# A change to a kernel

A Trainium2 kernel in raw Bass. Each change is traced through the code before it is run; then its result is given, and at the end why.

## The inputs

From the reference program:

~~~python
kernel_name = 'mk_vit_tower_d2_tok_img512_r4_bbe458'
~~~

The reference program's inputs, by name, type and shape:

~~~text
x: float32 [128, 3, 224, 224]
L0_tok_W: float32 [128, 2352]
L0_tok_b: float32 [128]
L0_tok_class_token: float32 [1, 128]
L0_tok_pos_embed: float32 [65, 128]
L0_attn_Wqkv: float32 [128, 1536]
L0_attn_bqkv: float32 [1536]
L0_attn_Wout: float32 [512, 128]
L0_attn_bout: float32 [128]
L0_attn_alphas_raw: float32 [3, 8]
L0_ffn_router_w: float32 [64, 128]
L0_ffn_w1: float32 [512, 128]
L0_ffn_b1: float32 [512]
L0_ffn_w2: float32 [128, 512]
L0_ffn_b2: float32 [128]
L1_attn_W_qkv: float32 [128, 2048]
L1_attn_W_out: float32 [1024, 128]
L1_attn_b_out: float32 [128]
L1_ffn_gate_w: float32 [128, 8]
L1_ffn_gate_b: float32 [8]
L1_ffn_w1: float32 [8, 128, 256]
L1_ffn_b1: float32 [8, 256]
L1_ffn_w2: float32 [8, 256, 128]
L1_ffn_b2: float32 [8, 128]
~~~

## The kernel

This version passes the check below. Parts that the changes do not touch are left out, as marked.

~~~python
import concourse.bass as bass
from concourse import mybir
from contextlib import ExitStack
FP32 = mybir.dt.float32
U32 = mybir.dt.uint32
BF16 = mybir.dt.bfloat16
ALU = mybir.AluOpType
ACT = mybir.ActivationFunctionType
AX = mybir.AxisListType
P = 128
D = 128
GRID = 8
# ... lines 13 to 18 left out
H, DH = 8, 64
INNER = H * DH
CH = INNER // P
# ... lines 22 to 66 left out
def patch_embed(nc, images, x_main, x_tail, h, ps, w_src, w_tok, b_tok, pos, cls, own_loads, later_loads, consts):
    n = CHUNK_IMAGES * PATCHES
    chunks = images // CHUNK_IMAGES
# ... lines 70 to 73 left out
    with ctx:
# ... lines 75 to 86 left out
        def _(act):
            for dst, src in own_loads:
                act.dma_start(dst, src).then_inc(own_loaded, 16)
            act.wait_ge(own_loaded, 16 * len(own_loads))
            act.wait_ge(tok_ps, 4)
            for dst, src in later_loads:
                act.dma_start(dst, src).then_inc(later_loaded, 16)
# ... lines 94 to 171 left out
        def _(dve):
# ... lines 173 to 175 left out
            nc.vector.tensor_scalar(hv[:, :, 0], pos[:, 0:1].to_broadcast([P, images]), cls[:, 0:1],
# ... lines 177 to 193 left out
def layer_norm(nc, tag, tokens, h, xn, ps, center_w, mean_w, spread_w, loads=(), fold=None):
# ... lines 195 to 202 left out
    with ctx:
# ... lines 204 to 221 left out
        if loads:
            loaded = sem(f"weights_in_{tag}")
            @block.sync
            def _(sp):
                for dst, src in loads:
                    sp.dma_start(dst, src).then_inc(loaded, 16)
# ... lines 228 to 341 left out
        self.before, self.all_ones = before, all_ones
# ... lines 343 to 349 left out
class Pace:
    def __init__(self, g, unroll, j, fixed, pairs):
        self.g, self.s, self.h = g, g * unroll + j, g * (unroll // 2) + j // 2
        self.j, self.even, self.fixed, self.pairs = j, j % 2 == 0, fixed, pairs
        self.edge = fixed and (g < 2 or self.s >= pairs)
# ... lines 355 to 357 left out
def paced(eng, pairs, depth, step, unroll=4):
# ... lines 359 to 374 left out
def attention(nc, tag, images, h, xn, ps, ident, w_qkv, w_out, w_out_sw, b_out, b_q, b_k, w_cls, alphas,
              w_dist, dist, dist_pair, mean_w, route=None, blocks=None):
    masked = alphas is not None
    pairs, quads = images // 2, images // 4
    assert pairs % 4 == 0
    lag_r = 6 if masked else 4
# ... lines 381 to 385 left out
    with ctx:
# ... lines 387 to 389 left out
        dv = sb(f"dv_{tag}", [P, 4, 2, CH, DH])
# ... lines 391 to 397 left out
        u_cls = sb(f"cls_out_{tag}", [P, images])
        if masked:
            v_raw = sb(f"v_raw_{tag}", [P, 2, 2, CH, DH])
# ... lines 401 to 407 left out
        else:
            wv = sb(f"dist_values_{tag}", [P, 4, D])
            s_row = sb(f"dist_sum_{tag}", [P, SEQ])
            u_dist = sb(f"cls_dist_{tag}", [P, images])
# ... lines 412 to 466 left out
            ahead = sb("rows_ahead_m", [P, 1])
            starts = sb("lower_starts_m", [P, E1 - 2])
            over = sb("lower_over_m", [P, E1 - 2])
            b_low = sb("block_lower_m", [P, 1])
            b_tri = sb("block_slope_m", [P, 2])
            b_high = sb("block_higher_m", [P, 1])
            b_base = sb("block_base_m", [P, 1])
            cols = sb("block_columns_m", [P, 3])
        def s(name):
            return sem(f"{name}_{tag}")
        cq_zero, cq_done = s("cq_zero"), s("cq_done")
        cls_ps, cls_sb = s("cls_ps"), s("cls_sb")
        xs_copied = s("xs_copied")
        qk_ps, qk_sb = s("qk_ps"), s("qk_sb")
        v_ps, v_sb, dv_done = s("v_ps"), s("v_sb"), s("dv_done")
        s_ps, max_done, below_done, exp_done = s("s_ps"), s("max_done"), s("below_done"), s("exp_done")
        sum_done, inv_done, norm_done = s("sum_done"), s("inv_done"), s("norm_done")
        t_ps, t_sb, tc_ps, tc_sb = s("t_ps"), s("t_sb"), s("tc_ps"), s("tc_sb")
        r_ps, r_sb = s("r_ps"), s("r_sb")
        o_ps, o_added, h_done = s("o_ps"), s("o_added"), s("h_done")
        if masked:
            low_done, keep_done, kept_done = s("low_done"), s("keep_done"), s("kept_done")
            va_done, dsum_done = s("va_done"), s("dsum_done")
            p_ps = [s(f"p{n}_ps") for n in range(2)]
            c_done = [s(f"c{n}_done") for n in range(2)]
        else:
            w_ps, w_sb = s("w_ps"), s("w_sb")
            extra_done = s("extra_done")
        if route:
            consts, diag_clear, diag_in = sem("consts_m"), sem("diag_clear_m"), sem("diag_in_m")
            gate_ps, gate_sb = sem("gate_ps_m"), sem("gate_sb_m")
            turned_ps, fifth_ps, rank_ps = sem("turned_ps_m"), sem("fifth_ps_m"), sem("rank_ps_m")
            wtt_ps, b2_ps = sem("wT_ps_m"), sem("b2_ps_m")
            turned_sb, ranks_sb, wtt_sb, b2_sb = sem("turned_sb_m"), sem("ranks_sb_m"), sem("wT_sb_m"), sem("b2_sb_m")
            stats_done, moments_done = sem("stats_m_s"), sem("moments_m_s")
            shift_done = sem("shift_m_s")
            log_done, rstd_done, scaled_done = sem("log_variance_m_s"), sem("rstd_m_s"), sem("scaled_logit_m_s")
            gap_done, eg_done, chosen_done, wt_done = (sem("gap_done_m"), sem("eg_done_m"), sem("chosen_m_s"),
                                                       sem("wt_done_m"))
            carry_done, slot_done, x_rows, added = (sem("carry_m_s"), sem("slot_m_s"), sem("x_rows_m"),
                                                    sem("rows_done_m"))
            sent = [sem(f"sent_m{i}") for i in range(2)]
            chain, pool_waited, dve_waited = sem("chain_m"), sem("pool_waited_m"), sem("dve_waited_m")
            cols_done, table_ps, table_done = sem("columns_m_s"), sem("table_ps_m"), sem("table_m_s")
# ... lines 511 to 517 stand in the diff
        def e_of(t):
            return e[:, 0 if masked else t.j % 2]
        def kept_of(t):
            return kept[:, :, :, :] if masked else e_of(t)
        def upto(eng, sm, value, most):
            if isinstance(value, int):
                value = min(value, most)
                if value <= 0:
                    return
            eng.wait_ge(sm, value)
        def score():
            return ps[:, 0:2, 0:CH * SEQ].rearrange("p b (c k) -> p b c k", k=SEQ)
        def cls_score():
            return ps[:, 0, CH * SEQ:(CH + 1) * SEQ]
        def over_keys(t, n=SEQ):
            return t.unsqueeze(3).to_broadcast([P, 2, CH, n])
        def columns(t, even):
            return t.rearrange("p b c k -> p (b c) k")[:, 0:2 * CH + 1] if even else t[:, :, 0:CH]
        def flat(t):
            return t.rearrange("p i c d -> p (i c d)")
        def cls_columns(t):
            return t[:, :].rearrange("p (i t) -> p i t", t=SEQ)[:, :, 0]
        RANK_COL = 2 * (D + E1)
        PER_LOOP = 2 * 18
        WHOLE = 1.5 * 2 ** 23
        def batch(t, lag):
            if t.fixed:
                k = t.s // 4 - lag
                return (k, k % 2) if 0 <= k < route.batches else None
            return 2 * t.g + (t.j // 4 - lag), (t.j // 4 - lag) % 2
        def turned_at(i, width=D + E1):
            first = P if i == 4 else (i % 2) * (D + E1)
            return ps[:, 6, first:first + width]
        def ranks_at(n):
            return ps[:, 6, RANK_COL:RANK_COL + n * PAIRS].rearrange("p (t e) -> p t e", e=PAIRS)
        def biases_at(i):
            return ps[:, 7, 0:D] if i == 4 else ps[:, 6, i * D:(i + 1) * D]
        if route:
            @block.sync
            def _(sp):
                sp.wait_ge(diag_clear, 1)
                for i in range(TM):
                    sp.dma_start(b2_diag[i * E1:(i + 1) * E1, i * D:(i + 1) * D], route.b2).then_inc(diag_in, 16)
                sp.wait_ge(diag_in, 16 * TM)
# ... lines 562 to 567 left out
        def _(pool):
# ... lines 569 to 610 left out
            def add_cls(t):
                quad = t.h - (4 if masked else 3)
                hq = h[:, bass.ds(quad * QUAD, QUAD)].rearrange("p (i t) -> p i t", t=SEQ)
                if masked:
                    sl = (t.j // 2) % 2
                    upto(pool, o_added, quad + 1, quads)
                    nc.gpsimd.tensor_tensor(hq, hq, z[:, sl, :].unsqueeze(2).to_broadcast([P, 4, SEQ]), ALU.add)\
                        .then_inc(h_done, 1)
                else:
# ... lines 620 to 625 left out
                    upto(pool, extra_done, 2 * quad + 1, 2 * quads)
# ... lines 627 to 629 left out
                    upto(pool, extra_done, 2 * quad + 2, 2 * quads)
                    upto(pool, o_added, quad + 1, quads)
                    nc.gpsimd.tensor_tensor(hq, hq, extra[:, sl, 1], ALU.add).then_inc(h_done, 1)
            def step(t):
# ... lines 634 to 641 left out
                if masked and t.has(5):
                    upto(pool, c_done[0], t.s - 4, pairs)
                    upto(pool, r_ps, t.s - 6, pairs)
                    nc.gpsimd.tensor_tensor(flat(dsum[:, (t.j - 5) % 2]), flat(dv[:, (t.j - 5) % 4]),
                                            flat(dc[0][:, (t.j - 5) % 2]), ALU.add).then_inc(dsum_done, 1)
                if t.even != masked and t.has(depth):
# ... lines 648 to 650 left out
                if masked and t.has(3):
                    upto(pool, v_sb, t.s - 2, pairs)
                    upto(pool, c_done[0], t.s - 4, pairs)
                    nc.gpsimd.tensor_tensor(va[0][:, (t.j - 3) % 2], v_raw[:, (t.j - 3) % 2], by_alpha(1),
                                            ALU.mult).then_inc(va_done, 1)
                if masked and t.has(2):
# ... lines 657 to 659 left out
                    nc.gpsimd.tensor_tensor(columns(kept, t.even), columns(e_of(t), t.even),
                                            columns(keep, t.even), ALU.mult).then_inc(kept_done, 1)
                if masked and t.has(3):
                    upto(pool, c_done[1], t.s - 6, pairs)
                    nc.gpsimd.tensor_tensor(va[1][:, (t.j - 3) % 4], v_raw[:, (t.j - 3) % 2], by_alpha(0),
                                            ALU.mult).then_inc(va_done, 1)
                if t.has(2):
# ... lines 667 to 673 left out
                    if t.even:
                        upto(pool, tc_ps, t.h - 1, quads)
# ... lines 676 to 678 left out
                    if t.even:
# ... lines 680 to 694 left out
        def _(act):
# ... lines 696 to 698 left out
            nc.scalar.activation(u_cls[:, :], ps[:, 2, 0:images], ACT.Identity, bias=b_out[:, 0:1])\
                .then_inc(cls_sb, 1)
            if not masked:
                nc.scalar.activation(u_dist[:, :], ps[:, 2, images:2 * images], ACT.Copy).then_inc(cls_sb, 1)
                nc.scalar.activation(s_row[:, :], ps[:, 2, 2 * images:2 * images + SEQ], ACT.Copy,
                                     scale=float(D)).then_inc(cls_sb, 1)
            if route:
                act.wait_ge(consts, 5 + E1 - 1)
                nc.scalar.activation(turn_w[:, 0:P], ident[:, :], ACT.Copy).then_inc(gate_sb, 1)
                act.wait_ge(gate_ps, 1)
                nc.scalar.activation(turn_w[:, P:P + E1], ps[:, 3, 0:E1], ACT.Copy).then_inc(gate_sb, 1)
            def qk_out(t, i):
                if not t.has(0):
                    return
                c = i + (0 if t.even else CH)
                upto(act, qk_ps, 4 * t.s + i + 1, 4 * pairs)
                bias = b_q if t.even else b_k
                nc.scalar.activation(qk[:, (t.j // 2) % 2, c, :], ps[:, QK_BANK[i], 0:QUAD],
                                     ACT.Identity if bias is not None else ACT.Copy,
                                     bias=bias[:, i:i + 1] if bias is not None else 0.0,
                                     scale=-1.0 if t.even else 1.0).then_inc(qk_sb, 1)
            def product_out(t, i):
                if not t.has(lag_r):
                    return
                upto(act, r_ps, t.s - lag_r + 1, pairs)
                k = (t.j - lag_r) % 4
                at = (k % 2, i) if masked else (i, k % 2)
                nc.scalar.activation(
                    res_t[:, k // 2, :, at[0], at[1], :],
                    ps[:, R_BANK[i], 0:CH * SEQ].rearrange("p (c q) -> p c q", q=SEQ), ACT.Copy).then_inc(r_sb, 1)
            def cls_queries(t):
                act.wait_ge(cq_zero, 1)
                upto(act, qk_sb, 4 * t.s + 4, 4 * pairs)
                upto(act, s_ps, t.s - 3, pairs)
                sl = (t.j // 2) % 2
                for b in range(2):
                    rows = slice(b * DH, (b + 1) * DH)
                    last = nc.scalar.activation(
                        cq[rows, sl, :].rearrange("p (c x) -> p c x", c=CH)[:, :, 0:4 * QH]
                        .rearrange("p c (i q) -> p c i q", q=QH)[:, :, :, b],
                        qk[rows, sl, 0:CH, :].rearrange("p c (i t) -> p c i t", t=SEQ)[:, :, :, 0], ACT.Copy)
                last.then_inc(cq_done, 1)
            def values_out(t):
                if not t.has(2):
                    return
                upto(act, v_ps, t.s - 1, pairs)
                if masked:
                    upto(act, va_done, 2 * t.s - 6, 2 * pairs)
                    nc.scalar.activation(flat(v_raw[:, t.j % 2]), ps[:, V_BANK, :], ACT.Copy).then_inc(v_sb, 1)
                else:
                    nc.scalar.activation(flat(dv[:, (t.j - 2) % 4]), ps[:, V_BANK, :], ACT.Copy)\
                        .then_inc(v_sb, 1)
# ... lines 751 to 760 stand in the diff
                if masked or not t.has(2):
                    return
                upto(act, w_ps, t.s - 1, pairs)
                nc.scalar.activation(wv[:, (t.j - 2) % 4, :], ps[:, W_BANK, 0:D], ACT.Copy).then_inc(w_sb, 1)
            def cls_probs_out(t):
                if t.even or not t.has(3):
                    return
                k = (t.j - 3) % 4
                upto(act, tc_ps, t.h, quads)
                nc.scalar.activation(
                    pt[:, k:k + 2, :, :, 0].rearrange("p s c i -> p s i c"),
                    ps[:, C_BANK, SUM:SUM + 16].rearrange("p (s i c) -> p s i c", s=2, i=2), ACT.Copy)\
                    .then_inc(tc_sb, 1)
            def copy_turned(t, half):
                if (at := batch(t, 2)) is None:
                    return
                k, par = at
                upto(act, turned_ps, 2 * k + half + 1, 2 * route.batches)
                upto(act, added, k - 1, route.batches)
                if half:
                    upto(act, rank_ps, k, route.batches)
                nc.scalar.activation(
                    turned[:, par, 2 * half:2 * half + 2, :],
                    ps[:, 6, 0:2 * (D + E1)].rearrange("p (t d) -> p t d", d=D + E1), ACT.Copy)\
                    .then_inc(turned_sb, 1)
            def copy_fifth(t):
                if (at := batch(t, 2)) is None or route.size(at[0]) == route.BATCH:
                    return
                act.wait_ge(fifth_ps, 1)
                nc.scalar.activation(turned[:, at[1], 4, :], turned_at(4), ACT.Copy).then_inc(turned_sb, 1)
            def copy_ranks(t):
                if (at := batch(t, 3)) is None:
                    return
                k, par = at
                n = route.size(k) + 1
                upto(act, rank_ps, k + 1, route.batches)
                upto(act, carry_done, k, route.batches)
                nc.scalar.activation(ranks[:, 0:n, :], ranks_at(n), ACT.Copy).then_inc(ranks_sb, 1)
            def copy_weights(t):
                if (at := batch(t, 3)) is None:
                    return
                k, par = at
                n = route.size(k) * E1
                upto(act, wtt_ps, k + 1, route.batches)
# ... lines 805 to 807 left out
                nc.scalar.activation(wtt[0:n, :], ps[0:n, 6, 0:P], ACT.Copy).then_inc(wtt_sb, 1)
# ... lines 809 to 818 left out
            def copy_biases(t):
# ... lines 820 to 824 left out
                if route.size(k) > route.BATCH:
                    nc.scalar.activation(rows[:, par, 4, D:2 * D], biases_at(4), ACT.Copy)
                nc.scalar.activation(rows[:, par, 0:4, D:2 * D],
                                     ps[:, 6, :].rearrange("p (t d) -> p t d", d=D), ACT.Copy).then_inc(b2_sb, 1)
            def empty_bank(t):
                ends = t.fixed and t.s >= pairs
                if t.j % 4 == 0:
                    copy_turned(t, 0)
                    if ends:
                        normalise_rows(t)
                elif t.j % 4 == 1:
                    copy_turned(t, 1)
                    copy_ranks(t)
                    if not ends:
                        normalise_rows(t)
                elif t.j % 4 == 2:
                    copy_weights(t)
                    copy_fifth(t)
                else:
                    copy_biases(t)
            def deviations(t):
                if (at := batch(t, 2)) is None:
                    return
                k, par = at
                n = route.size(k)
                upto(act, moments_done, k + 1, route.batches)
                nc.scalar.activation(log_var[:, 0:n], moments[:, par, 0:n, 1], ACT.Ln, bias=eps[:, 0:1])\
                    .then_inc(log_done, 1)
                upto(act, log_done, k + 1, route.batches)
                upto(act, x_rows, k - 1, route.batches)
                upto(act, shift_done, k - 1, route.batches)
                nc.scalar.activation(rstd[:, par, 0:n], log_var[:, 0:n], ACT.Exp, scale=-0.5).then_inc(rstd_done, 1)
            def exp_gaps(t):
                if (at := batch(t, 3)) is None:
                    return
                k, par = at
                upto(act, gap_done, k + 1, route.batches)
                n = route.size(k)
                nc.scalar.activation(eg[:, 0:n], gap[:, 0:n], ACT.Exp).then_inc(eg_done, 1)
            def exps(t):
                if not t.has(2):
                    return
                upto(act, below_done, t.s - 1, pairs)
                nc.scalar.activation(columns(e_of(t), t.even), columns(e_of(t), t.even), ACT.Exp, scale=-SCALE)\
# ... lines 869 to 883 stand in the diff
                    values_out(t)
                    qk_out(t, 0)
                    exps(t)
                    if route and t.j % 4 == 0:
                        exp_gaps(t)
                    if route and t.j % 4 == 3:
                        deviations(t)
                    cls_probs_out(t)
                    qk_out(t, 1)
                    dist_out(t)
                    qk_out(t, 2)
                    qk_out(t, 3)
                scaled_values_out(t)
                if t.even and t.has(0):
                    cls_queries(t)
                if route:
                    empty_bank(t)
            paced(act, pairs, whole_depth, step, unroll)
            if route:
                act.wait_ge(table_done, 1)
                blocks.scalar(act)
        @block.vector
        def _(dve):
            def order_out(t, n):
                lag = 4 + n
                if not masked or not t.has(lag):
                    return
                upto(dve, p_ps[n], t.s - lag + 1, pairs)
                upto(dve, va_done, 2 * (t.s - lag) + 1 + n, 2 * pairs)
                if n == 0:
                    upto(dve, dsum_done, t.s - 5, pairs)
                nc.vector.tensor_tensor(flat(dc[n][:, (t.j - lag) % 2]), ps[:, 2 + n, :],
                                        flat(va[n][:, (t.j - lag) % (2 + 2 * n)]), ALU.add).then_inc(c_done[n], 1)
            def probs_out(t):
                if not t.has(3):
                    return
                upto(dve, t_ps, t.s - 2, pairs)
                k = (t.j - 3) % 4
                src = ps[:, T_BANK, :].rearrange("p (c i q) -> p (c i) q", c=CH, i=2)
                out = pt[:, k].rearrange("p c i q -> p (c i) q")
                if masked:
                    upto(dve, tc_sb, t.h - (1 if t.even else 0), quads)
                    nc.vector.tensor_tensor(out[:, :, 1:SEQ], src, out[:, :, 0:1].to_broadcast([P, 2 * CH, PATCHES]),
                                            ALU.subtract).then_inc(t_sb, 1)
                else:
                    nc.vector.tensor_copy(out[:, :, 1:SEQ], src).then_inc(t_sb, 1)
            def add_out(t):
                if t.even == masked or not t.has(depth):
                    return
                quad = t.h - (4 if masked else 3)
                upto(dve, o_ps, quad + 1, quads)
                hq = h[:, bass.ds(quad * QUAD, QUAD)].rearrange("p (n i t) -> p n i t", n=2, i=2)
                oq = ps[:, O_BANK, O_COL:O_COL + QUAD]
                if masked:
                    oq = oq.rearrange("p (i t) -> p i t", t=SEQ)
                    hq = hq.rearrange("p n i t -> p (n i) t")
                    upto(dve, h_done, quad - 1, quads)
# ... lines 941 to 945 left out
                nc.vector.tensor_tensor(hq, oq, hq, ALU.add).then_inc(o_added, 1)
# ... lines 947 to 1134 left out
            def step(t):
# ... lines 1136 to 1141 left out
                if t.has(2):
                    upto(dve, s_ps, t.s - 1, pairs)
                    last = nc.vector.tensor_reduce(neg_max[:, :, 0:CH], score(), AX.X, ALU.min)
                    if t.even:
# ... lines 1146 to 1154 left out
                    if t.even:
# ... lines 1156 to 1158 left out
                    if masked:
# ... lines 1160 to 1162 left out
                        if t.even:
                            last = nc.vector.max(low8[:, 0, CH, :], cls_score())
                        last.then_inc(low_done, 1)
                if t.has(2) and masked:
# ... lines 1167 to 1169 left out
                    if t.even:
# ... lines 1171 to 1177 left out
                if t.has(2):
                    upto(dve, kept_done if masked else exp_done, t.s - 1, pairs)
                    if t.even:
# ... lines 1181 to 1184 left out
                    nc.vector.tensor_reduce(sums, columns(kept_of(t), t.even), AX.X, ALU.add).then_inc(sum_done, 1)
# ... lines 1186 to 1205 left out
                find_blocks()
                blocks.vector(dve)
        @block.tensor
        def _(pe):
            last = nc.tensor.matmul(ps[:, 2, 0:images], w_cls[:, :], cls_columns(xn), start=True, stop=True)
            if not masked:
                nc.tensor.matmul(ps[:, 2, images:2 * images], w_dist[:, :], cls_columns(xn), start=True, stop=True)
                last = nc.tensor.matmul(ps[:, 2, 2 * images:2 * images + SEQ], mean_w[0:SEQ, :], dist[0:SEQ, :],
                                        start=True, stop=True)
            last.then_inc(cls_ps, 1)
            if route:
                nc.tensor.matmul(ps[:, 3, 0:E1], route.center_w, route.gate, start=True, stop=True).then_inc(gate_ps, 1)
            pe.wait_ge(cls_sb, 1 if masked else 3)
            if route:
                pe.wait_ge(gate_sb, 2)
                pe.wait_ge(diag_in, 16 * TM)
            def scores(t):
                if not t.has(2):
                    return
                if t.even:
                    upto(pe, qk_sb, 4 * t.s, 4 * pairs)
                    upto(pe, cq_done, t.h, quads)
                upto(pe, keep_done if masked else below_done, t.s - 2, pairs)
                sl, first = (t.j - 2) // 2 % 2, 0 if t.even else 2
                if t.even:
                    for c in range(CH):
                        for i in range(4):
                            nc.tensor.matmul(ps[i * QH:(i + 1) * QH, 0, CH * SEQ:(CH + 1) * SEQ],
                                             cq[:, sl, (c * 4 + i) * QH:(c * 4 + i + 1) * QH],
                                             qk[:, sl, CH + c, i * SEQ:(i + 1) * SEQ],
                                             start=(c == 0), stop=(c == CH - 1))
                for c in range(CH):
                    for i in range(2):
                        for b in range(2):
                            rows = slice(b * DH, (b + 1) * DH)
                            t0 = (first + i) * SEQ
                            last = nc.tensor.matmul(
                                ps[i * PATCHES:(i + 1) * PATCHES, b, c * SEQ:(c + 1) * SEQ],
                                qk[rows, sl, c, t0 + 1:t0 + SEQ], qk[rows, sl, CH + c, t0:t0 + SEQ],
                                start=True, stop=True)
                last.then_inc(s_ps, 1)
            def project_qk(t, i):
                if not t.has(0):
                    return
# ... lines 1250 to 1259 stand in the diff
                nc.tensor.matmul(ps[:, QK_BANK[i], 0:QUAD], w_qkv[:, c * P:(c + 1) * P],
                                 xn[:, t.h * QUAD:(t.h + 1) * QUAD], start=True, stop=True).then_inc(qk_ps, 1)
            def last_product(t):
                if not t.has(lag_r):
                    return
                k = (t.j - lag_r) % 4
                upto(pe, v_sb, t.s - 3, pairs)
                upto(pe, t_sb, t.s - 3, pairs)
                upto(pe, tc_sb, t.h - 1, quads)
                if t.edge:
                    upto(pe, r_sb, 2 * (t.s - lag_r), images)
                for c in range(CH):
                    for i in range(2):
                        for b in range(2):
                            rows, half = slice(b * DH, (b + 1) * DH), b ^ i
                            last = nc.tensor.matmul(
                                ps[half * DH:(half + 1) * DH, R_BANK[i], c * SEQ:(c + 1) * SEQ],
# ... lines 1277 to 1282 stand in the diff
                upto(pe, c_done[1], t.s - 5, pairs)
                upto(pe, dsum_done, t.s - 5, pairs)
                if t.edge:
                    upto(pe, r_sb, 2 * (t.s - lag_r), images)
                def order(n, i, c):
                    lag = 4 + n
                    k = (t.j - lag) % 4
                    values = dv[:, k] if n == 0 else dc[0][:, (t.j - lag) % 2]
                    col = (i * CH + c) * DH
                    for b in range(2):
                        rows = slice(b * DH, (b + 1) * DH)
                        last = nc.tensor.matmul(ps[rows, 2 + n, col:col + DH], pt[rows, k, c, i, 1:SEQ],
                                                values[rows, i, c, :], start=True, stop=True)
                    if i == 1 and c == CH - 1:
                        last.then_inc(p_ps[n], 1)
                def crossed(values, i, c, cols, first):
                    k = (t.j - 6) % 4
                    for b in range(2):
                        rows, other = slice(b * DH, (b + 1) * DH), slice((1 - b) * DH, (2 - b) * DH)
                        last = nc.tensor.matmul(ps[other, R_BANK[i], c * SEQ:c * SEQ + cols],
                                                values[rows, (t.j - 6) % 2, i, c, :], pt[rows, k, c, i, 0:cols],
                                                start=first, stop=not first)
                    if i == 1 and c == CH - 1 and not first:
                        last.then_inc(r_ps, 1)
                for c in range(CH):
                    for i in range(2):
                        if t.has(4):
                            order(0, i, c)
                        if t.has(6):
                            crossed(dc[1], i, c, SEQ, True)
                    for i in range(2):
                        if t.has(5):
                            order(1, i, c)
                        if t.has(6):
                            crossed(dsum, i, c, 1, False)
            def project_v(t):
# ... lines 1319 to 1330 stand in the diff
                heads = w_qkv[:, 2 * INNER:3 * INNER].rearrange("p (c b d) -> p b c d", c=CH, b=2)
                for i in range(2):
                    for b in range(2):
                        last = nc.tensor.matmul(
                            ps[b * DH:(b + 1) * DH, V_BANK, i * CH * DH:(i + 1) * CH * DH]
                            .rearrange("p (c d) -> p c d", c=CH),
                            xs[:, k, i * PATCHES:(i + 1) * PATCHES], heads[:, b], start=True, stop=True)
                last.then_inc(v_ps, 1)
            def transpose_cls(t):
# ... lines 1340 to 1348 stand in the diff
                    last = nc.tensor.matmul(
                        ps[b * DH:(b + 1) * DH, C_BANK, SUM:SUM + 16].rearrange("p (i c) -> p i c", i=4),
                        prob[:, 0, H, :], pick[:, :, :, b], start=True, stop=True)
                last.then_inc(tc_ps, 1)
            def transpose_probs(t):
# ... lines 1354 to 1364 stand in the diff
                                               ident[:, :])
                last.then_inc(t_ps, 1)
            def project_dist(t):
                if masked or not t.has(2):
                    return
                upto(pe, w_sb, t.s - 2, pairs)
                if t.even:
                    upto(pe, o_added, t.h - 2, quads)
                nc.tensor.matmul(ps[:, W_BANK, 0:D], xs[:, (t.j - 2) % 4, :], w_dist[:, :], start=True, stop=True)\
                    .then_inc(w_ps, 1)
            def project_out(t):
                if t.even != masked or not t.has(depth - 1):
# ... lines 1377 to 1383 stand in the diff
                if t.edge:
                    upto(pe, o_added, t.h - (4 if masked else 2), quads)
                sl = (t.j // 2) % 2
                half = QUAD // 2
                if masked:
                    for c in range(CH):
                        last = nc.tensor.matmul(ps[:, O_BANK, O_COL:O_COL + QUAD], w_out_sw[:, c, :],
                                                res_t[:, sl, c].rearrange("p n i t -> p (n i t)"),
                                                start=(c == 0), stop=(c == CH - 1))
                for i, w in enumerate((w_out, w_out_sw) if not masked else ()):
                    for c in range(CH):
                        last = nc.tensor.matmul(ps[:, O_BANK, O_COL + i * half:O_COL + (i + 1) * half], w[:, c, :],
                                                res_t[:, sl, c, i].rearrange("p n t -> p (n t)"),
                                                start=(c == 0 and i == 0), stop=False)
                if not masked:
                    for n in range(2):
                        last = nc.tensor.matmul(
                            ps[:, O_BANK, O_COL:O_COL + QUAD].rearrange("p (i n t) -> p i n t", i=2, n=2)[:, :, n, :],
                            wv[:, (t.j - 5 + n) % 4, :], dist_pair[:, :, :], start=False, stop=(n == 1))
                last.then_inc(o_ps, 1)
            def bank_empty(t):
                k, j = divmod(t.s - 1, 4)
                if j < 2:
                    upto(pe, turned_sb, 2 * (k - 2) + j + 1, 2 * route.batches)
                if j == 1:
                    upto(pe, ranks_sb, k - 2, route.batches)
                if j == 2:
                    upto(pe, wtt_sb, k - 2, route.batches)
                    if k - 2 == LAST:
                        pe.wait_ge(turned_sb, 2 * route.batches + 1)
                if j == 3:
                    upto(pe, b2_sb, k - 2, route.batches)
            def claim_bank(t):
                upto(pe, v_sb, t.s - 1, pairs)
                bank_empty(t)
            def turn_rows(t, half):
                if (at := batch(t, 2)) is None:
                    return
                k, par = at
                claim_bank(t)
                upto(pe, h_done, 2 * k + half + 1, quads)
                for i in (2 * half, 2 * half + 1):
                    first = (k * route.BATCH + i) * P
                    last = nc.tensor.matmul(turned_at(i), h[:, first:first + P], turn_w[:, :], start=True, stop=True)
# ... lines 1428 to 1444 left out
                    last = nc.tensor.matmul(ranks_at(n + 1)[:, i + 1:n + 1], route.all_ones,
                                            chosen[:, par, i:i + 1].to_broadcast([P, n - i, PAIRS]),
                                            start=False, stop=(i == n - 1))
                last.then_inc(rank_ps, 1)
            def turn_weights(t):
                if (at := batch(t, 3)) is None:
                    return
                k, par = at
                n = route.size(k)
                claim_bank(t)
                upto(pe, wt_done, k + 1, route.batches)
                nc.tensor.transpose(ps[0:n * E1, 6, 0:P], wt[:, 0:n, :].rearrange("p t e -> p (t e)"),
                                    ident[:, :]).then_inc(wtt_ps, 1)
            def weigh_biases(t):
                if (at := batch(t, 3)) is None:
                    return
                k, par = at
                n = route.size(k)
                claim_bank(t)
                upto(pe, wtt_sb, k + 1, route.batches)
                if n > route.BATCH:
                    upto(pe, o_added, quads, quads)
                    upto(pe, w_sb, pairs, pairs)
                for i in range(n):
                    whole_rows = n > route.BATCH
                    last = nc.tensor.matmul(biases_at(i), wtt[0:n * E1, :], b2_diag[0:n * E1, i * D:(i + 1) * D],
                                            start=True, stop=not whole_rows)
                    if whole_rows:
                        first = (k * route.BATCH + i) * P
                        last = nc.tensor.matmul(biases_at(i), h[:, first:first + P], ident[:, :],
                                                start=False, stop=True)
                last.then_inc(b2_ps, 1)
            def step(t):
                attend(t)
                if route and t.j % 4 == 0:
                    turn_rows(t, 0)
                if route and t.j % 4 == 1:
                    turn_rows(t, 1)
                    rank_rows(t)
                if route and t.j % 4 == 2:
                    turn_weights(t)
                    turn_fifth(t)
                if route and t.j % 4 == 3:
                    weigh_biases(t)
# ... lines 1489 to 1501 stand in the diff
                    project_v(t)
                    transpose_cls(t)
                    project_qk(t, 0)
                    project_qk(t, 1)
                    project_dist(t)
                    transpose_probs(t)
                    project_qk(t, 2)
                    project_qk(t, 3)
                project_out(t)
            unrolled(pairs, whole_depth, step)
            if route:
                pe.wait_ge(cols_done, 1)
                for c in range(3):
                    last = nc.tensor.transpose(ps[0:1, 4, c * P:(c + 1) * P], cols[:, c:c + 1], ident[:, :])
                last.then_inc(table_ps, 1)
                blocks.tensor(pe)
        stage_block.close()
        if route:
            return
        with nc.Block() as clearing:
            @clearing.sync
            def _(sp):
                for sm in spent:
                    sp.sem_clear(sm)
        spent.clear()
def routed_mlp(nc, tokens, h, xn, ps, router, expert_ids, before, all_ones, ident, w1, b1, w2, b2):
    T = 5
    GN = T * P
    G = tokens // GN
    assert G * GN == tokens
    n = GN // 2
    C = F0 // P
    L = T * E0
    ctx, sb, sem = stage_scope(nc)
    with ctx:
        logit = sb("logits_r", [P, G, T, E0])
        prob = sb("prob_r", [P, G, T, E0])
        top = sb("top8_r", [P, G, T, 8])
        idx = sb("index8_r", [P, 2, T, 8], U32)
        idf = sb("index_r", [P, 2, T, 2])
        total = sb("prob_sum_r", [P, 2, T])
        inv = sb("inv_sum_r", [P, 2, T])
        first = sb("first_choice", [P, 2, T, E0])
        second = sb("second_choice", [P, 2, T, E0])
# ... lines 1546 to 1635 left out
        def _(act):
            for g in range(G + 1):
                if g < G:
                    act.wait_ge(l_ps, g + 1)
                    nc.scalar.activation(logit[:, g], logits_ps(g), ACT.Copy).then_inc(l_copied, 1)
# ... lines 1641 to 1649 left out
            def copy_gate(g):
                since(act, y_done, 2 * g - 2)
                for k, (t0, t1) in enumerate(PARTS):
                    act.wait_ge(bc_ps, 2 * g + k + 1)
                    nc.scalar.activation(gate_all[:, g % 2, t0 * P:t1 * P], ps[:, 2 + k, 0:(t1 - t0) * P],
                                         ACT.Copy).then_inc(bc_done, 1)
# ... lines 1656 to 1737 left out
class PairBlocks:
# ... lines 1739 to 1761 left out
        self.nc, self.ps, self.ident, self.region = nc, ps, ident, region
# ... lines 1763 to 1834 left out
        nc, ps, blk, hid, xt, RB = self.nc, self.ps, self.blk, self.hid, self.xt, self.RB
# ... lines 1836 to 1870 left out
    def scalar(self, act):
        nc, ps, hid, xt, wb, RW, WB = self.nc, self.ps, self.hid, self.xt, self.wb, self.RW, self.WB
        since = self.since
        def copy_xt(s):
            act.wait_ge(self.bt_ps, s + 1)
            since(act, self.up_hi, s - 1)
            nc.scalar.activation(xt[:, s % 2, :], ps[:, 7 * (s % 2), 0:P], ACT.Copy).then_inc(self.bt_sb, 1)
        def fetch_weights(s):
            column = act.value_load(self.table[0:1, 1, s:s + 1], min_val=0, max_val=WB * (E1 - 1))
            since(act, self.y_ps, s - RW + 1)
            nc.scalar.activation(wb[:, s % RW, 0, :], self.w_all[:, :, :].rearrange("p e c -> p (e c)")[
                :, bass.ds(column, WB)], ACT.Copy).then_inc(self.w_lo_sb, 1)
# ... lines 1883 to 1901 left out
        nc, ps, hid, wb, blk, half_y, ys = self.nc, self.ps, self.hid, self.wb, self.blk, self.half_y, self.ys
# ... lines 1903 to 1938 left out
def vit_tower(nc, A, images, out):
    tokens = images * SEQ
    spent.clear()
    ctx = ExitStack()
    with ctx:
        ps = ctx.enter_context(nc.psum_tensor("ps", [P, 8, BANK], FP32))
# ... lines 1945 to 1975 left out
        with ExitStack() as patch_scope:
# ... lines 1977 to 1984 left out
            patch_embed(nc, images, A["x_main"][0], A["x_tail"][0], h, ps, A["w_tok"][0], S["w_tok"], S["b_tok"],
# ... lines 1986 to 1990 left out
        attention(nc, "a0", images, h, xn, ps, S["ident"], S["a0_wqkv"], S["a0_wout"], S["a0_wout_sw"], b_out0,
# ... lines 1992 to 2016 left out
        attention(nc, "a1", images, h, xn, ps, S["ident"], S["a1_wqkv"], S["a1_wout"], S["a1_wout_sw"],
                  S["a1_bout"], None, None, w_cls, None, w_dist, S["dist"], dist_pair, mean_w, route, blocks)
def kernel(x, L0_tok_W, L0_tok_b, L0_tok_class_token, L0_tok_pos_embed, L0_attn_Wqkv, L0_attn_bqkv,
# ... lines 2020 to 2028 left out
    images = x.shape[0]
    chunks = images // CHUNK_IMAGES
# ... lines 2031 to 2093 left out
    out = nc.dram_tensor("out", (images * SEQ, D), FP32, kind="ExternalOutput").ap()
    vit_tower(nc, A, images, out)
    r = run_bass_kernel_spmd(nc, [arrays], core_ids=[0])
    return r.results[0]["out"].reshape(images, SEQ, D)
~~~

## The check

Each version is built for the chip and then run in the instruction-level simulator with its race detector on. The run must end, and the outputs must be finite and agree with the reference within bounds. A version can fail by a data race, a semaphore race, a deadlock, NaN or inf, wrong values, a read of memory that it has not written, or a refusal by the build. The simulator fills memory that was never written with NaN and refuses most reads of bytes that still belong to an earlier tile. The race detector takes semaphore waits and drains, with what follows from them, as order. Queue order serves between TensorE's matmuls and transposes, except in the row-tile case below; on another engine it does not order a compute instruction's write after an earlier compute instruction's read, whatever the distance. It also counts as data races, when nothing orders them, two engines on one PSUM bank and 32-partition quadrant, reads included; two matmuls from different row tiles of one tiling mode into one bank and quadrant; and two Pool instructions in which different Q7 cores both read or both write the same 16 partitions, the cores being counted from each operand's start partition. A wait on an engine's compute instruction covers its earlier compute instructions. Most reads of SBUF or PSUM bytes last written under another tensor's name are refused, padding included.

## Change 1, to the kernel above

~~~diff
--- before.py
+++ after.py
@@ -511,7 +511,7 @@
             blocks.begin(nc, sb, sem, ps, ident, route.region, route.table, route.pad_i, route.part_i)
         stage_block = ExitStack()
         block = stage_block.enter_context(nc.Block())
-        QK_BANK, R_BANK, T_BANK, V_BANK, C_BANK = (((7, 6, 6, 7), (4, 5), 5, 4, 5) if masked else
+        QK_BANK, R_BANK, T_BANK, V_BANK, C_BANK = (((6, 4, 5, 7), (4, 5), 2, 7, 7) if masked else
                                                    ((4, 5, 4, 5), (2, 3), 3, 6, 2))
         O_BANK, O_COL = (6, 0) if masked else (7, D)
         W_BANK = 7
@@ -751,10 +751,10 @@
             def scaled_values_out(t):
                 if not masked or not t.has(2):
                     return
-                src = ps[:, V_BANK, :].rearrange("p (i c d) -> p i c d", i=2, c=CH)
+                upto(act, v_sb, t.s - 1, pairs)
                 upto(act, dsum_done, t.s - 5, pairs)
                 for c in range(CH):
-                    last = nc.scalar.activation(dv[:, (t.j - 2) % 4, :, c, :], src[:, :, c, :], ACT.Copy,
+                    last = nc.scalar.activation(dv[:, (t.j - 2) % 4, :, c, :], v_raw[:, t.j % 2, :, c, :], ACT.Copy,
                                                 scale=alphas[:, c, 2:3])
                 last.then_inc(dv_done, 1)
             def dist_out(t):
@@ -869,15 +869,13 @@
                     .then_inc(exp_done, 1)
             def step(t):
                 if masked:
-                    qk_out(t, 0)
-                    qk_out(t, 1)
+                    values_out(t)
                     exps(t)
                     product_out(t, 0)
                     product_out(t, 1)
-                    qk_out(t, 2)
-                    qk_out(t, 3)
                     cls_probs_out(t)
-                    values_out(t)
+                    for i in range(4):
+                        qk_out(t, i)
                 else:
                     product_out(t, 0)
                     product_out(t, 1)
@@ -1250,10 +1248,14 @@
                 if masked:
                     if i == 0:
                         upto(pe, qk_sb, 4 * t.s, 4 * pairs)
-                    elif i == 1 and not t.even:
-                        upto(pe, o_added, t.h - 3, quads)
-                    elif i == 2:
-                        upto(pe, qk_sb, 4 * t.s + 2, 4 * pairs)
+                        if not t.even:
+                            upto(pe, o_added, t.h - 3, quads)
+                    elif i < 3:
+                        upto(pe, r_sb, 2 * (t.s - lag_r) + i, images)
+                    else:
+                        upto(pe, v_sb, t.s - 1, pairs)
+                        if not t.even:
+                            upto(pe, tc_sb, t.h, quads)
                 else:
                     upto(pe, qk_sb, 4 * t.s + i - 1, 4 * pairs)
                 c = i + (0 if t.even else CH)
@@ -1277,6 +1279,7 @@
                                 dv[rows, k, i, c, :], pt[rows, k, c, i, :], start=True, stop=True)
                 last.then_inc(r_ps, 1)
             def products(t):
+                upto(pe, qk_sb, 4 * t.s, 4 * pairs)
                 upto(pe, dv_done, t.s - 2, pairs)
                 upto(pe, t_sb, t.s - 3, pairs)
                 upto(pe, c_done[0], t.s - 4, pairs)
@@ -1319,12 +1322,11 @@
                 if not t.has(2):
                     return
                 upto(pe, xs_copied, t.s - 1, pairs)
+                upto(pe, v_sb, t.s - 2, pairs)
                 if masked:
-                    upto(pe, r_sb, 2 * (t.s - lag_r) + 1, images)
-                    if t.edge:
-                        upto(pe, dv_done, t.s - 2, pairs)
+                    upto(pe, qk_sb, 4 * t.s, 4 * pairs)
+                    upto(pe, tc_sb, t.h - 1, quads)
                 else:
-                    upto(pe, v_sb, t.s - 2, pairs)
                     if route:
                         bank_empty(t)
                 k = (t.j - 2) % 4
@@ -1340,9 +1342,10 @@
                 if t.even or not t.has(3):
                     return
                 upto(pe, norm_done, t.s - 2, pairs)
-                upto(pe, r_sb, 2 * (t.s - lag_r) + (2 if masked else 1), images)
-                if masked and t.edge:
-                    upto(pe, t_sb, t.s - 3, pairs)
+                if masked:
+                    upto(pe, v_sb, t.s - 1, pairs)
+                else:
+                    upto(pe, r_sb, 2 * (t.s - lag_r) + 1, images)
                 pick = ident[:, :].rearrange("p (i x) -> p i x", i=4)[:, :, 0:H]\
                     .rearrange("p i (c b) -> p i c b", b=2)
                 for b in range(2):
@@ -1354,11 +1357,12 @@
                 if not t.has(3):
                     return
                 upto(pe, norm_done, t.s - 2, pairs)
-                upto(pe, r_sb, 2 * (t.s - lag_r) + 2, images)
-                if masked and t.edge:
-                    upto(pe, t_sb, t.s - 3, pairs)
-                if masked and not t.even:
-                    upto(pe, tc_sb, t.h, quads)
+                if masked:
+                    upto(pe, c_done[0], t.s - 3, pairs)
+                    if t.edge:
+                        upto(pe, t_sb, t.s - 3, pairs)
+                else:
+                    upto(pe, r_sb, 2 * (t.s - lag_r) + 2, images)
                 chunks = prob[:, (t.j - 3) % 2].rearrange("p h k -> p (h k)")
                 for c in range(CH):
                     last = nc.tensor.transpose(ps[:, T_BANK, c * P:(c + 1) * P], chunks[:, c * P:(c + 1) * P],
@@ -1377,7 +1381,7 @@
                     return
                 if masked:
                     upto(pe, r_sb, 2 * t.s - 12, images)
-                    upto(pe, qk_sb, 4 * t.s + 3, 4 * pairs)
+                    upto(pe, qk_sb, 4 * t.s + 1, 4 * pairs)
                 else:
                     upto(pe, r_sb, 2 * t.s - 6, images)
                     upto(pe, w_sb, t.s - 1, pairs)
@@ -1489,13 +1493,11 @@
             def attend(t):
                 scores(t)
                 if masked:
-                    project_qk(t, 0)
-                    project_qk(t, 1)
+                    project_v(t)
                     products(t)
-                    project_qk(t, 2)
-                    project_qk(t, 3)
                     transpose_cls(t)
-                    project_v(t)
+                    for i in range(4):
+                        project_qk(t, i)
                     transpose_probs(t)
                 else:
                     last_product(t)
~~~

### Trace

1. The hunks in order.
 - Masked banks become QK (6,4,5,7), R (4,5), T 2, V 7, C 7. O stays 6, scores 0 and 1, `order` 2 and 3.
 - `scaled_values_out` reads `v_raw` instead of PSUM, with a wait on `v_sb`.
 - ACT `step`: `values_out` comes first, then `exps`, both `product_out`, `cls_probs_out`, and four `qk_out`.
 - `project_qk` gets waits on `qk_sb`, `o_added`, `r_sb`, `v_sb` and `tc_sb`.
 - `products` adds `qk_sb`. `project_v` adds `v_sb`, `qk_sb` and `tc_sb`, and drops `r_sb` and `dv_done`.
 - `transpose_cls` waits on `v_sb`. `transpose_probs` waits on `c_done[0]` and drops `r_sb` and `tc_sb`.
 - `project_out` waits for `4*s+1`.
 - PE `attend`: scores, v, products, cls, qk 0..3, probs, then out.

2. Counts after masked step s: `v_sb` s-1 (first at s=2), `qk_sb` 4s+4, `r_sb` 2(s-5), `t_sb` s-2, `c_done[0]` s-3, `c_done[1]` s-4, `dv_done` s-1. `tc_sb` rises on odd s to (s-1)/2 = h. At s=3 this is 1.

3. Bank 7, `project_v(s)`. Earlier readers are `qk_out(s-1,3)`, `values_out(s-1)` and `cls_probs_out`. The waits are `qk_sb` 4s (all of step s-1), `v_sb` s-2 (step s-1) and `tc_sb` h-1. For s=4, h-1=1, the increment of s=3. For s=5, h-1=1, again s=3. All readers are covered.

4. Bank 7, `transpose_cls(s)`, odd s. It follows `project_v(s)`, whose reader is covered by `v_sb` s-1. The last odd step is pairs+1, where `project_v` still runs, so the qk wait is inherited there too. `qk3(s)` waits `v_sb` s-1 and, on odd s, `tc_sb` h. On even s the `tc_sb` h-1 in `project_v` covers the older read. At s=1 both values are 0 and nothing is outstanding except `qk_out(0,3)`, covered by `qk_sb` 4 at i=0.

5. Banks 4 and 5. `crossed` in `products(s)` comes after `qk_out(s-1,1..2)`: new `qk_sb` 4s. Against `product_out(s-1)`: `qk1(s-1)` waited `r_sb` 2(s-7)+1 = 2s-13, the exact value after `product_out(s-1,0)`; `qk2(s-1)` waited 2s-12, the value after `product_out(s-1,1)`. Once qk stops, `t.edge` gives 2(s-6). At s=6, `qk1` waits 1 and `qk2` waits 2. Bank 4 pairs with `R_BANK[0]` and bank 5 with `R_BANK[1]`, so the indices fit.

6. Bank 2 is shared by `order(0)` and the transposed probabilities. `products(s)` waits `t_sb` s-3 (`probs_out(s-1)`) and `c_done[0]` s-4 (`order_out(s-1,0)`). `transpose_probs(s)` waits `c_done[0]` s-3, which is `order_out(s,0)` after its read. That wait also separates the row-tiled `order` matmuls from the full-array transpose, since DVE waited on `p_ps[0]`. At s=3 the value is 0 and no `order` has run; the cls projection in bank 2 is closed by `pe.wait_ge(cls_sb, 1 ...)`. At s=pairs+2 the value is pairs-1, reachable.

7. Bank 6. Even s: `qk0`, then `project_out`, which waits `qk_sb` 4s+1, so `qk_out(s,0)` has read. Odd s+1: `qk0` waits `o_added` h-3; for s+1=9, h=4, the value is 1, the first `add_out`. `qk0` on the next even step inherits it. In the tail the edge wait h-4 covers the preceding odd step. `r_sb` 2s-12 covers both results through step s-1. No hole appears.

8. `v_raw`: is ACT's read in `scaled_values_out(s)` ordered after its own write? `v_sb` s-1 is waited, so yes. The Trainium skill's PSUM page gives ScalarE reads of any such operand as legal; this one is SBUF, which ScalarE also reads. The slice `[P,2,DH]` matches `dv`.

9. Is the overwrite of `v_raw[s%2]` at step s+2 ordered after that ACT read? Queue order does not serve on ACT. `values_out(s+2)` waits `v_ps` s+1, signalled by `project_v(s+2)`, issued after `products(s+1)` waited `dv_done` s-1, which is `scaled_values_out(s)`. The chain closes it. Pool's reads of that slot happen at its step s+1 and raise `va_done` to 2(s-1) = 2(s+2)-6, the value waited for.

10. `pt`: ACT writes slots s-3 and s-2 on odd s. Previous readers are `crossed` at s-1 and s. `tc_ps` h comes from `transpose_cls(s)`, still after `products(s)`. DVE's write of slot s-3 waits for `transpose_probs(s)`, also later. The column-0 read is ordered by DVE's `tc_sb` wait before `t_sb`. `res_t` slots used by `project_out(s)` are rewritten at s+2, after `r_ps` from `products(s+2)`. `qk` slots are rewritten at s+4, after `qk_ps` that follows `scores(s+3)`; `cls_queries` reads are covered by `cq_done` in `scores(s+2)`.

11. Deadlock across PE and ACT. PE `project_v(s)` needs only step s-1 of ACT plus `xs_copied` s-1. ACT `values_out(s)` needs that and Pool step s-1. `products(s)` needs step s-1 values. `qk1(s)` needs `product_out(s,0)`, behind `exps(s)`, which needs `below_done` from `scores(s)`. The old `transpose_probs(s)` already waited for `r_sb` of step s, so DVE's score work cannot sit behind `probs_out(s)`. `qk3` needs `cls_probs_out(s)`, whose producer precedes all qk.

12. Does `add_out(s)` on odd steps come too late in DVE? The old `qk1(s)` waited on the same `o_added` h-3 before `products(s)`, so `add_out` does not hang on later work of that PE step.

13. Two places rest on omitted lines. The copy that raises `xs_copied` to s-1 must not sit behind Pool's `kept` product of step s, because `values_out(s)` now precedes `exps(s)`; the copy's place is not printed. The unmasked path already has `values_out` before `exps`. `order_out(t,0)` must precede `probs_out(t)` on DVE, because `transpose_probs(s)` now waits for it; the calls are not printed. Neither gives a fault from printed lines.

14. The unmasked path: `project_v` keeps `v_sb` s-2, `transpose_cls` keeps +1 and `transpose_probs` keeps +2. It is unchanged in effect.

15. The riskiest new access is `transpose_probs` into bank 2 beside `order(0)`, closed by `upto(pe, c_done[0], t.s - 3, pairs)` and by `t_sb` in `products`. Every moved bank has a matching wait. The remaining risk is a cycle through the omitted DVE or Pool order. The version is forecast to pass.

Verdict before the run: it passes the check (chance of passing: 82 in 100).

### Result

The version passed the check. It also gave the right result on a Trainium2 chip.

## Why change 1 passed

A near version deadlocked:

~~~text
DeadlockException: Deadlock detected!
simulate(): machine quiescent with 33 timeline(s) still parked — deadlock:
  core 0 I-10477: parked on SemWait { wait: SyncWait { sync_type: semaphore, id: 97, ant_name: Some("barrier_Pool_Activation_PE_DVE_SP_release"), wait_mode: sem_ge_imm, wait_value: Some(1), wait_reg: None }, receive_overhead_ns: 0 }
  core 0 I-1416: parked on SemWait { wait: SyncWait { sync_type: semaphore, id: 153, ant_name: Some("v_ps_a0"), wait_mode: sem_ge_imm, wait_value: Some(2), wait_reg: None }, receive_overhead_ns: 8 }
[cut]
~~~

From that version to this one:

~~~diff
--- before.py
+++ after.py
@@ -1326,5 +1326,5 @@
                 if masked:
                     upto(pe, qk_sb, 4 * t.s, 4 * pairs)
-                    upto(pe, tc_sb, t.h - (1 if t.even else 0), quads)
+                    upto(pe, tc_sb, t.h - 1, quads)
                 else:
                     if route:
~~~

The easiest place to break is the wait that `project_v` takes on `tc_sb` now that V_BANK and C_BANK are both 7. It must cover the last read by `cls_probs_out`, yet must not ask for one that a later PE instruction feeds. `attend` issues `project_v(t)` before `transpose_cls(t)`, and `cls_probs_out` on odd step s raises `tc_sb` to h only after that step's `transpose_cls`. `upto(pe, tc_sb, t.h - 1, quads)` asks for 0 at s=3 (skipped), then 1 at s=4 and at s=5. Each is the newest read already fed.

The near version asked for `t.h` on odd steps. At s=3 that is 1, so PE waits in `project_v(3)` for an increment whose matmuls stand behind it in its own queue. `v_ps` never reaches 2, and the message shows I-1416 parked on `v_ps_a0` with value 2. That is `upto(act, v_ps, t.s - 1, pairs)` in `values_out(3)`. The message as cut names no PE wait; that PE is parked on `tc_sb` follows from the arithmetic and from the one line that differs between the two versions.

The rule comes from the code and PE's in-order issue of matmuls, which the Trainium skill's PSUM page states: a wait must not require a later instruction of the same queue. `qk3` may ask for `tc_sb` h because it is issued after `transpose_cls`.

The trace in hindsight. The trace closed the real risk. Step 3 decided it: "For s=4, h-1=1, the increment of s=3. For s=5, h-1=1, again s=3" recounts correctly, and step 11 adds that `project_v(s)` "needs only step s-1 of ACT". Step 4 rightly allows `tc_sb` h in `qk3`, after `transpose_cls`. The trace did not say outright that h on odd steps would hang.

Step 13 rested on left-out lines: the place of the `xs` copy on Pool, and the order of `order_out` and `probs_out` on DVE. Steps 11 and 12 inferred DVE order from the old waits. The pass settles that none of these forms a cycle in the simulator, and the chip run also ended with the right result.

To carry over. When two PSUM users are moved into one bank and their issue order on PE is swapped, compute for even and odd steps which increment each bank wait asks for, and check that no matmul feeding it stands later in the PE queue.
